# A change to a kernel

A Trainium2 kernel in raw Bass. Each change is traced through the code before it is run; then its result is given, and at the end why.

## The inputs

From the reference program:

~~~python
kernel_name = 'mk_decoder_preln_d1_seqx_r4_98bcc9'
~~~

The reference program's inputs, by name, type and shape:

~~~text
x: float32 [1, 2048, 256]
ctx_1024: float32 [1, 1601, 256]
L0_attn_Wq: float32 [256, 256]
L0_attn_Wk: float32 [256, 256]
L0_attn_Wv: float32 [256, 256]
L0_attn_Wo: float32 [256, 256]
L0_attn_Wg1: float32 [256, 16]
L0_attn_Wg2: float32 [16, 256]
L0_attn_norm_w: float32 [256]
L0_xattn_W_q: float32 [256, 256]
L0_xattn_b_q: float32 [256]
L0_xattn_W_k: float32 [256, 256]
L0_xattn_b_k: float32 [256]
L0_xattn_W_v: float32 [256, 256]
L0_xattn_b_v: float32 [256]
L0_xattn_W_o: float32 [256, 256]
L0_xattn_b_o: float32 [256]
L0_ffn_keys: float32 [16, 256]
L0_ffn_w1: float32 [16, 1024, 256]
L0_ffn_b1: float32 [16, 1024]
L0_ffn_w2: float32 [16, 256, 1024]
L0_ffn_b2: float32 [16, 256]
L0_ffn_rw: float32 [16, 256]
L0_ffn_rb: float32 [16]
~~~

## The kernel

This version passes the check below. Parts that the changes do not touch are left out, as marked.

~~~python
from contextlib import ExitStack
import numpy as np
import concourse.bass as bass
from concourse import mybir
ALU = mybir.AluOpType
ACT = mybir.ActivationFunctionType
F32 = mybir.dt.float32
BF16 = mybir.dt.bfloat16
U32 = mybir.dt.uint32
I32 = mybir.dt.int32
AX_X = mybir.AxisListType.X
P = 128
N = 2048
D = 256
KD = D // P
H = 16
HD = D // H
BLK = 512
NB = N // BLK
CH = 128
NC = BLK // CH
FT = 2 * D // P
HPT = H // FT
KEYS = 1601
KT = -(-KEYS // P)
# ... lines 26 to 28 left out
TOPK = 4
F = 1024
# ... lines 31 to 36 left out
def constants():
# ... lines 38 to 41 left out
    rope = np.ascontiguousarray(np.tile(both, (HPT, 1)).astype(np.float32))
# ... lines 43 to 61 left out
def decoder_layer(nc, d):
    with ExitStack() as ctx:
        def sb(name, shape, dt=F32):
            return ctx.enter_context(nc.sbuf_tensor(name, shape, dt))
        def sem(name):
            return ctx.enter_context(nc.semaphore(name))
        psum = ctx.enter_context(nc.psum_tensor("psum", [P, 8, BLK], F32))
        x_t = sb("x_t", [P, KD, N])
        const = sb("const", [P, 6, P])
        mean_w, ident, causal = const[:, 0, :], const[:, 1, :], const[:, 2, :]
        own_state, expert_no, head_rows, half_rows = const[:, 3, 0:64], const[:, 3, 64:64 + EXP], const[:, 3, 96:96 + HPT], const[:, 4, 0:2]
        eps_ln = sb("eps_ln", [P, 1])
        eps_rms = sb("eps_rms", [P, 1])
        ones = sb("ones", [P, BLK])
        cent = sb("cent", [P, KD, BLK])
        sq = sb("sq", [P, KD, BLK])
        lnv = sb("lnv", [P, BLK])
        rstd = sb("rstd", [P, BLK])
        xn = sb("xn", [P, KD, BLK])
        ld_x0, ld_x, ld_const, ld_rope, ld_aw, ld_xw, ld_ctx, out_done = (sem(s) for s in (
            "ld_x0", "ld_x", "ld_const", "ld_rope", "ld_aw", "ld_xw", "ld_ctx", "out_done"))
        set_up = sem("set_up")
# ... lines 84 to 98 left out
        SHIFT = NPR * HD
        assert SHIFT == 96
        kps, kk_in, kp0, kr0, kp1, kp2, k_out, k_sqd, k_lps, k_lmax, k_neg, ld_wk = (sem("k_" + n) for n in (
            "kps", "kk_in", "kp0", "kr0", "kp1", "kp2", "out", "sqd", "lps", "lmax", "neg", "ld_wk"))
        a_sems = []
        with ExitStack() as st, nc.Block() as block:
            def sba(name, shape, dt=F32):
                return st.enter_context(nc.sbuf_tensor(name, shape, dt))
            def sema(name):
# ... lines 108 to 125 stand in the diff
            g1 = sba("g1", [H, BLK])
            gs = sba("gs", [P, KD, BLK])
            kft = sba("kft", [P, 2, FT, P])
            am = sba("am", [P, 2, 4, FT, CH])
# ... lines 130 to 140 stand in the diff
            k_sq = xn[:, :, 0:KPART]
            minus = sba("minus", [P, BLK // 2], BF16)
            s_wos = sema("wos")
            s_mean = sema("mean"); s_cent = sema("cent"); s_sq = sema("sq"); s_var = sema("var")
# ... lines 145 to 151 stand in the diff
            s_ktp = sema("ktp"); s_kft = sema("kft"); s_aps = sema("aps"); s_am = sema("am")
            s_avr = sema("avr"); s_out = sema("out"); s_std = sema("std"); s_st = sema("st"); s_og = sema("og")
            s_osq = sema("osq"); s_ss = sema("ss"); s_lno = sema("lno"); s_ro = sema("ro"); s_on = sema("on")
            s_wps = sema("wps"); s_x1 = sema("x1")
            def k_bank(i, f):
                return 6 if i > 0 else 1 + f
# ... lines 158 to 160 left out
            def _(sp):
                sp.dma_start(const[:, :, :], d["const"]).then_inc(ld_const, 16)
                sp.dma_start(x_t[:, :, 0:BLK], d["x_t"][:, :, 0:BLK]).then_inc(ld_x0, 16)
                sp.dma_start(a_wk[:], d["a_wk"]).then_inc(ld_wk, 16)
                for dst, name in ((ctx_t, "ctx_t"), (x_wk, "x_wk"), (x_bk, "x_bk")):
                    sp.dma_start(dst[:], d[name]).then_inc(ld_ctx, 16)
                for dst, name in ((a_wv, "a_wv"), (a_wg1, "a_wg1"), (a_wq, "a_wq"), (a_wg2, "a_wg2"), (a_wo, "a_wo"), (a_nw, "a_nw")):
                    sp.dma_start(dst[:], d[name]).then_inc(ld_aw, 16)
                sp.dma_start(rope[:, :], d["rope"]).then_inc(ld_rope, 16)
                sp.dma_start(x_t[:, :, BLK:N], d["x_t"][:, :, BLK:N]).then_inc(ld_x, 16)
# ... lines 171 to 178 left out
                        sp.dma_start(k_dram[n].rearrange("(t p) n -> p t n", p=P)[:, :, i * KPART:(i + 1) * KPART],
                                     kp[:, n]).then_inc(k_out, 16)
            @block.gpsimd
# ... lines 182 to 189 stand in the diff
                        src = v_pl[:, 2 * u:2 * u + 2, 0:D].rearrange("p c (h e d) -> p c h e d", e=2, d=HD)
                        for c in range(2):
                            for e in range(2):
                                dst = v_hd[:, 2 * u + c].rearrange("p (h e) d -> p h e d", e=2)
                                pool.tensor_scalar(dst[:, :, e, HD * e:HD * e + HD], src[:, c, :, e, :], 1.0, 1.0,
                                                   ALU.mult, ALU.mult).then_inc(s_vhd, 1)
# ... lines 196 to 218 left out
            def _(act):
                def squares(b):
                    act.wait_ge(s_cent, b + 1)
# ... lines 222 to 260 stand in the diff
                        act.wait_ge(s_vhd, 8 * (i - 1) + 4 * u + 4)
                    act.activation(v_pl[:, 2 * u:2 * u + 2, 0:D], psum[:, 6 + u, :].rearrange("p (c n) -> p c n", c=2),
                                   ACT.Copy).then_inc(s_vpl, 1)
                def gate_low(i):
                    act.wait_ge(s_h1, i + 1)
                    act.activation(g1[:], psum[0:H, 6, :], ACT.Copy).then_inc(s_g1, 1)
                def gate_exp(i, t):
# ... lines 268 to 270 left out
                    act.activation(gs[:, t, :], psum[:, 6 + t, :], ACT.Exp, scale=-1.0).then_inc(s_eg, 1)
                def gate_log(i):
                    act.wait_ge(s_eg, KD * i + KD)
                    act.activation(gs[:], gs[:], ACT.Ln, bias=ones[:, 0:1]).then_inc(s_g2, 1)
                def gate(i):
                    act.wait_ge(s_g2, i + 1)
                    act.activation(gs[:], gs[:], ACT.Exp, scale=-1.0).then_inc(s_gs, 1)
                def turned_keys(i, c):
# ... lines 279 to 282 left out
                    act.activation(kft[:, c % 2], psum[:, 7, :].rearrange("p (f t) -> p f t", f=FT), ACT.Copy).then_inc(s_kft, 1)
                def context_keys(i):
                    for t in range(KD):
                        act.wait_ge(kps, KD * i + t + 1)
                        if i > 0 and t == 0:
                            act.wait_ge(k_lps, i)
                        act.activation(kk[:, t, i * KPART:(i + 1) * KPART], psum[:, 5 + t, 0:KPART], ACT.Identity,
                                       bias=x_bk[:, t:t + 1]).then_inc(kk_in, 1)
                        act.activation(k_sq[:, t], psum[:, 5 + t, 0:KPART], ACT.Square, bias=x_bk[:, t:t + 1]).then_inc(k_sqd, 1)
                act.preload_act_table_set("natural_log_exp_and_others")
                act.wait_ge(set_up, 6)
                squares(0)
                deviations(0)
# ... lines 296 to 335 stand in the diff
            @block.vector
# ... lines 337 to 350 stand in the diff
                    dve.tensor_scalar(dmx[:, f:f + 1], nbm[:, f:f + 1], ngm[:, f:f + 1], 0.0, ALU.subtract,
                                      ALU.min).then_inc(s_dmx, 1)
                    dve.wait_ge(s_dmx, n)
                    dve.tensor_tensor(ngm[:, f:f + 1], nbm[:, f:f + 1], ngm[:, f:f + 1], ALU.min).then_inc(s_ngm, 1)
# ... lines 355 to 382 stand in the diff
                    if n >= 2:
                        dve.wait_ge(s_avr, n - 1)
                    for u in range(2):
                        dve.tensor_tensor(am[:, c % 2, 2 * u:2 * u + 2].rearrange("p b f t -> p (b f) t"),
                                          psum[:, 1 + 2 * u:3 + 2 * u, :].rearrange("p b (f t) -> p (b f) t", f=FT),
                                          causal.unsqueeze(1).to_broadcast([P, 2 * FT, CH]), ALU.mult).then_inc(s_am, 1)
                def new_state(i, c):
                    n = NC * i + c + 1
                    dve.wait_ge(s_out, n)
                    dve.tensor_tensor(st_d[:], psum[:, 0, :].rearrange("p (f n) -> p f n", f=FT)[:, :, 0:64],
                                      own_state.unsqueeze(1).to_broadcast([P, FT, 64]), ALU.mult).then_inc(s_std, 1)
                    dve.wait_ge(s_std, n)
                    dve.wait_ge(s_st, (NC + 1) * i + c + 1)
                    dve.tensor_tensor(st8[:, (c + 1) % 2], st8[:, c % 2], st_d[:], ALU.add).then_inc(s_st, 1)
                def gated(i, c):
# ... lines 398 to 400 left out
                        dve.wait_ge(s_wps, KD * i)
                    dve.tensor_tensor(og[:, :, c * CH:(c + 1) * CH], psum[:, 5, 0:KD * CH].rearrange("p (k t) -> p k t", k=KD),
                                      gs[:, :, c * CH:(c + 1) * CH], ALU.mult).then_inc(s_og, 1)
# ... lines 404 to 410 stand in the diff
                        dve.tensor_tensor(x_t[:, t, i * BLK:(i + 1) * BLK], psum[:, 5 - 5 * t, :], x_t[:, t, i * BLK:(i + 1) * BLK],
                                          ALU.add).then_inc(s_x1, 1)
                def longest_key(i):
                    dve.wait_ge(k_lps, i + 1)
                    dve.tensor_reduce(k_len4[:, i:i + 1], psum[0:H, 0, 0:KPART], AX_X, ALU.max).then_inc(k_lmax, 1)
                dve.memset(eps_ln[:], LN_EPS).then_inc(set_up, 1)
                dve.memset(eps_rms[:], RMS_EPS).then_inc(set_up, 1)
                dve.memset(ones[:], 1.0).then_inc(set_up, 1)
                dve.memset(ngm[:], 0.0).then_inc(set_up, 1)
                dve.memset(zz[:, :, BLK - 1:BLK], 1.0).then_inc(set_up, 1)
                dve.wait_ge(set_up, 6)
                dve.memset(st8[:], 0.0).then_inc(s_wos, 1)
# ... lines 423 to 425 left out
                centred(0)
                normalised(0)
                dve.wait_ge(ld_aw, 16 * 6)
# ... lines 429 to 466 stand in the diff
                residual(NB - 1)
            @block.tensor
# ... lines 469 to 480 stand in the diff
                        mm = pe.matmul(psum[:, k_bank(i, f), :], a_wk[:, k, f * P:(f + 1) * P], xa[:, i % 2, k, :], start=k == 0, stop=k == KD - 1)
                    mm.then_inc(s_kps, 1)
                def queries(i, f):
                    for k in range(KD):
                        mm = pe.matmul(psum[:, 1 + f, :], a_wq[:, k, f * P:(f + 1) * P], xa[:, i % 2, k, :], start=k == 0, stop=k == KD - 1)
                    mm.then_inc(s_qps, 1)
                def value_rows(i, u):
                    for c in range(2):
                        for k in range(KD):
                            mm = pe.matmul(psum[:, 6 + u, c * D:(c + 1) * D], xa[:, i % 2, k, (2 * u + c) * CH:(2 * u + c + 1) * CH],
                                           a_wv[:, k, :], start=k == 0, stop=k == KD - 1)
                    mm.then_inc(s_vps, 1)
                def gate_low(i):
                    pe.wait_ge(s_vpl, 2 * i + 1)
                    for k in range(KD):
                        mm = pe.matmul(psum[0:H, 6, :], a_wg1[:, k, :], xa[:, i % 2, k, :], start=k == 0, stop=k == KD - 1)
# ... lines 497 to 513 stand in the diff
                    for t in range(KD):
                        for k in range(KD):
                            mm = pe.matmul(psum[:, 5 - 5 * t, :], a_wos[:, k, t * P:(t + 1) * P], og[:, k, :], start=k == 0, stop=k == KD - 1)
                        mm.then_inc(s_wps, 1)
# ... lines 518 to 524 stand in the diff
                    for f in range(FT):
                        if c == 0:
                            pe.wait_ge(s_qf, FT * i + f + 1)
                        for g in range(HPT):
                            r = slice(32 * g, 32 * g + 32)
                            mm = pe.matmul(psum[:, a_bank(g), f * CH:(f + 1) * CH], kf[r, i % 2, f, t], qc[r, f, t],
                                           start=True, stop=True, skip_group_check=True)
                    mm.then_inc(s_aps, 1)
                def turned_keys(i, c):
                    if c == 0:
                        pe.wait_ge(s_eg, KD * i + KD)
                    else:
                        pe.wait_ge(s_kft, NC * i + c)
                    for ff in range(FT):
                        mm = pe.transpose(psum[:, 7, ff * P:(ff + 1) * P], kf[:, i % 2, ff, c * CH:(c + 1) * CH], ident)
                    mm.then_inc(s_ktp, 1)
                def carried(i, c):
                    pe.wait_ge(s_st, (NC + 1) * i + c + 1)
# ... lines 543 to 546 left out
                    for ff in range(FT):
                        at = 64 * (ff % 2)
                        pe.matmul(psum[at:at + 64, 5, (ff // 2) * CH:(ff // 2 + 1) * CH], st8[:, c % 2, ff, :],
                                  qc[:, ff, c * CH:(c + 1) * CH], start=ff < 2, stop=False, skip_group_check=True)
                def outer(i, c):
                    pe.wait_ge(s_kft, NC * i + c + 1)
# ... lines 553 to 569 left out
                def context_keys(i):
                    for t in range(KD):
                        if i > 0:
                            pe.wait_ge(k_sqd, KD * (i - 1) + t + 1)
                        for k in range(KD):
                            mm = pe.matmul(psum[:, 5 + t, 0:KPART], x_wk[:, k, t * P:(t + 1) * P], ctx_t[:, k, i * KPART:(i + 1) * KPART],
                                           start=k == 0, stop=k == KD - 1)
                        mm.then_inc(kps, 1)
# ... lines 578 to 586 left out
                mean(0)
                variance(0)
                pe.wait_ge(ld_ctx, 16 * 3)
                context_keys(0)
                pe.wait_ge(ld_wk, 16)
# ... lines 592 to 602 stand in the diff
                    key_lengths(i)
                pe.wait_ge(ld_aw, 16 * 6)
                pe.wait_ge(k_lmax, NB)
                pe.wait_ge(s_wos, 2 + KD)
                pe.wait_ge(ld_x, 16)
# ... lines 608 to 647 stand in the diff
                        if c + 1 < NC:
                            scores(i, c + 1)
                out_norm(NB - 1)
# ... lines 651 to 658 left out
        s_qop = [sem("b_qop_%d" % g) for g in range(4)]
        def load_query_parts(sp, i, g):
            heads = slice(4 * g, 4 * g + 4)
            for r, n in enumerate(Q_PART):
                sp.dma_start(q_op[r * HD:(r + 1) * HD, heads],
                             q_dram[n].rearrange("(h j) n -> j h n", j=HD)[:, heads, bass.ds(i * BLK, BLK)]).then_inc(s_qop[g], 16)
# ... lines 665 to 669 left out
        with ExitStack() as st, nc.Block() as block:
# ... lines 671 to 682 left out
            k_row, vps, v_in, v_set, ld_bv = (sem("k_" + n) for n in ("row", "vps", "v_in", "v_set", "ld_bv"))
            s_mean, s_cent, s_sq, s_var, s_lnv, s_rstd, s_xn = (sem("q_" + n) for n in ("mean", "cent", "sq", "var", "lnv", "rstd", "xn"))
            s_bias, s_qps, s_qq, s_qp0, s_qr0, s_qp1, s_qp2 = (sem("q_" + n) for n in ("bias", "qps", "qq", "qp0", "qr0", "qp1", "qp2"))
            s_qsq, s_qlp, s_qlen, s_btop, s_lnb, s_shift, s_bmax, s_few, s_flag, s_qout, s_mout = (sem("q_" + n) for n in (
                "qsq", "qlp", "qlen", "btop", "lnb", "shift", "bmax", "few", "flag", "qout", "mout"))
            @block.sync
            def _(sp):
                sp.dma_start(x_bv[:], d["x_bv"].partition_broadcast(P)).then_inc(ld_bv, 16)
                sp.wait_ge(k_out, 16 + 16 * 3 * NB)
                for r, n in enumerate(K_PART):
                    sp.dma_start(k_op[r * HD:(r + 1) * HD], k_dram[n].rearrange("(h j) n -> j h n", j=HD)[:, :, 0:KEYS]).then_inc(k_row, 16)
# ... lines 694 to 713 left out
            def _(act):
                def squares(b):
                    act.wait_ge(s_cent, b + 1)
                    if b > 0:
                        act.wait_ge(s_var, b)
                    act.activation(sq[:], cent[:], ACT.Square).then_inc(s_sq, 1)
                def deviations(b):
                    act.wait_ge(s_var, b + 1)
                    act.activation(lnv[:], psum[:, 0, :], ACT.Ln, bias=eps_ln[:, 0:1]).then_inc(s_lnv, 1)
                    act.wait_ge(s_lnv, b + 1)
                    if b > 0:
                        act.wait_ge(s_xn, b)
                    act.activation(rstd[:], lnv[:], ACT.Exp, scale=-0.5).then_inc(s_rstd, 1)
                def queries(b):
                    for t in range(KD):
                        act.wait_ge(s_qps, KD * b + t + 1)
                        if b > 0 and t == 0:
                            act.wait_ge(s_qp2, b)
                        act.activation(qq[:, t, :], psum[:, 2 + t, :], ACT.Identity, bias=q_bias[:, t:t + 1],
                                       scale=float(HD) ** -0.5).then_inc(s_qq, 1)
                    act.wait_ge(s_qq, KD * b + KD)
                    if b > 0:
                        act.wait_ge(s_qlp, b)
                    act.activation(q_sq[:], qq[:], ACT.Square).then_inc(s_qsq, 1)
                def shifts(b):
                    act.wait_ge(s_btop, b + 1)
                    act.activation(q_len[:, b, :], q_len[:, b, :], ACT.Ln).then_inc(s_lnb, 1)
                    act.wait_ge(s_lnb, b + 1)
                    act.activation(shift[:, b, :], q_len[:, b, :], ACT.Exp, scale=0.5).then_inc(s_shift, 1)
# ... lines 743 to 754 left out
            def _(dve):
# ... lines 756 to 783 left out
                def values(kt):
                    rows = min(P, KEYS - kt * P)
# ... lines 786 to 822 left out
            def _(pe):
                def mean(b):
                    if b > 0:
                        pe.wait_ge(s_lnv, b)
                    for k in range(KD):
                        mm = pe.matmul(psum[:, 0, :], mean_w, x_t[:, k, b * BLK:(b + 1) * BLK], start=k == 0, stop=k == KD - 1)
                    mm.then_inc(s_mean, 1)
# ... lines 830 to 834 left out
                def queries(b):
                    pe.wait_ge(s_xn, b + 1)
                    if b > 0:
                        pe.wait_ge(s_qq, KD * b)
                    for t in range(KD):
                        for k in range(KD):
                            mm = pe.matmul(psum[:, 2 + t, :], x_wq[:, k, t * P:(t + 1) * P], xn[:, k, :], start=k == 0, stop=k == KD - 1)
                        mm.then_inc(s_qps, 1)
# ... lines 843 to 849 left out
                def values(kt):
                    rows = min(P, KEYS - kt * P)
# ... lines 852 to 940 left out
        with ExitStack() as st:
# ... lines 942 to 949 left out
            s_sc, s_ex, s_pv, s_os, s_dn, s_rd, s_odd, s_on, s_wps, s_x2 = (sem("b_" + n) for n in (
# ... lines 951 to 956 left out
            keys = sbb("keys", [P, KD, EXP])
# ... lines 958 to 969 left out
            top = sbb("top", [P, NC, 8])
# ... lines 971 to 973 left out
            wsum = sbb("wsum", [P, NC])
            oh = sbb("oh", [P, NC, TOPK, EXP])
# ... lines 976 to 980 left out
            slot = sbb("slot", [P, NC, TOPK])
            slot_i = sbb("slot_i", [P, NC, TOPK], I32)
            slot_t = sbb("slot_t", [P, NC, TOPK])
            entry = sbb("entry", [P, NC, TOPK, 2])
            need_i = sbb("need_i", [P, EXP], I32)
            need = sbb("need", [P, EXP])
# ... lines 987 to 999 stand in the diff
            w1 = arena[:, 0:2 * W1].rearrange("p (a n) -> p a n", a=2)
            w2 = arena[:, 2 * W1:2 * W1 + 2 * W2].rearrange("p (a f n) -> p a f n", a=2, f=FF)
# ... lines 1002 to 1019 left out
            def _(sp):
                sp.dma_start(keys[:], d["f_keys"]).then_inc(l_r, 16)
# ... lines 1022 to 1054 left out
                sp.wait_ge(s_etile, 18)
# ... lines 1056 to 1061 left out
                sp.wait_ge(s_scat, 16 * TT * TOPK)
# ... lines 1063 to 1073 left out
            def _(pool):
                pool.wait_ge(s_pad, 16)
                with pool.Fori(0, NB) as j:
                    rows = bass.ds(j * BLK, BLK)
                    pool.wait_ge(s_x2, KD * j + KD)
                    pool.tensor_copy(x2b, x_t[:, :, rows]).then_inc(s_x2b, 1)
                    pool.wait_ge(s_cent, j + 1)
                    pool.tensor_tensor(sq[:], cent[:], cent[:], ALU.mult).then_inc(s_pair, 1)
                    pool.wait_ge(s_pair, 2 * j + 1)
                    pool.tensor_tensor(sq[:, 0, :], sq[:, 0, :], sq[:, 1, :], ALU.add).then_inc(s_sq, 1)
                    pool.wait_ge(s_x2r, 2 * j + 2)
                    pool.dma_start(y_rows[rows].rearrange("(t p) c -> p t c", p=P), x2r).then_inc(s_yout, 16)
                    pool.wait_ge(s_xn, j + 1)
                    pool.tensor_tensor(sq[:], xn[:], xn[:], ALU.mult).then_inc(s_pair, 1)
                    pool.wait_ge(s_pair, 2 * j + 2)
                    pool.tensor_tensor(sq[:, 0, :], sq[:, 0, :], sq[:, 1, :], ALU.add).then_inc(s_xsq, 1)
# ... lines 1090 to 1092 left out
                    pool.dma_start(xn_rows[rows].rearrange("(t p) c -> p t c", p=P), xr).then_inc(s_xout, 16)
                    placed = pool.to_reg(7 * j + 7)
                    pool.wait_ge(s_pad, 16)
                    pool.wait_ge(s_slot, placed)
                    for c in range(NC):
                        for k in range(TOPK):
                            pool.indirect_dma_start(out=slot_rows, out_offset=bass.IndirectOffsetOnAxis(ap=slot_i[:, c, k:k + 1].bitcast(U32), axis=0),
                                                    in_=entry[:, c, k, :], in_offset=None).then_inc(s_scat, 16)
# ... lines 1101 to 1134 left out
            def _(act):
# ... lines 1136 to 1143 left out
                def steps(i, first):
                    for n in range(GR):
                        for e in range(2):
# ... lines 1147 to 1151 left out
                            rows = min(P, KEYS - (n % KT) * P)
# ... lines 1153 to 1163 left out
                def hidden(t, a):
                    for b in range(2):
                        act.wait_ge(s_hp, 2 * t + b + 1)
                        for f in range(FF // 2 * b, FF // 2 * (b + 1)):
                            act.activation(hid[:, a, f, :], psum[:, 2 * a + b, (f % 4) * P:(f % 4 + 1) * P], ACT.Gelu,
                                           bias=w1[:, a, KD * F + f:KD * F + f + 1]).then_inc(s_hid, 1)
# ... lines 1170 to 1176 left out
            def _(dve):
# ... lines 1178 to 1247 left out
                def entries(j):
# ... lines 1249 to 1260 left out
                    within = psum[:, 7, EXP * NC:2 * EXP * NC].rearrange("p (e t) -> p e t", e=EXP)
# ... lines 1262 to 1389 left out
            def _(pe):
                def scores(i, n):
                    g, kt = divmod(n, KT)
                    rows = min(P, KEYS - kt * P)
# ... lines 1394 to 1406 left out
                def weighted(i, n):
                    g, kt = divmod(n, KT)
                    rows = min(P, KEYS - kt * P)
# ... lines 1410 to 1427 left out
                def mean(j):
                    pe.wait_ge(s_x2, KD * j + KD)
                    for k in range(KD):
                        mm = pe.matmul(psum[:, 7, :], mean_w, x_t[:, k, bass.ds(j * BLK, BLK)], start=k == 0, stop=k == KD - 1)
                    mm.then_inc(s_mean, 1)
# ... lines 1433 to 1464 left out
                def counts(j):
                    pe.wait_ge(s_lg, j + 1)
                    pe.wait_ge(s_oh, 3 * j + 3)
                    picked = chosen[:].rearrange("p e t -> p (e t)")
                    pe.matmul(psum[:, 7, 0:EXP * NC], ones[:, 0:P], picked, start=True, stop=True)
                    pe.matmul(psum[:, 7, EXP * NC:2 * EXP * NC], causal, picked, start=True, stop=True).then_inc(s_cnt, 1)
# ... lines 1471 to 1545 left out
                pe.wait_ge(s_within, 5 * NB)
# ... lines 1547 to 1561 left out
                        gathered(t + 2)
                    second(t, t % 2, t // 2 + 1)
def layouts(i):
# ... lines 1565 to 1580 stand in the diff
        "x_wq": rows(i["L0_xattn_W_q"].T), "x_wk": rows(i["L0_xattn_W_k"].T), "x_wv": rows(i["L0_xattn_W_v"].T),
        "x_wo": paired(i["L0_xattn_W_o"].T), "x_bq": column(i["L0_xattn_b_q"]), "x_bk": column(i["L0_xattn_b_k"]),
        "x_bv": i["L0_xattn_b_v"].reshape(D), "x_bo": column(i["L0_xattn_b_o"]),
        "f_keys": rows(i["L0_ffn_keys"].T), "f_rw": rows(i["L0_ffn_rw"].T), "f_rb": i["L0_ffn_rb"].reshape(EXP),
        "f_b2": np.ascontiguousarray(i["L0_ffn_b2"]), "rconst": routing_constants(),
        "f_w1": np.concatenate([i["L0_ffn_w1"].transpose(0, 2, 1).reshape(EXP, KD, P, F).transpose(0, 2, 1, 3).reshape(EXP, P, KD * F),
                                i["L0_ffn_b1"].reshape(EXP, FF, P).transpose(0, 2, 1)], axis=2),
        "f_w2": np.ascontiguousarray(i["L0_ffn_w2"].transpose(0, 2, 1).reshape(EXP, FF, P, D).transpose(0, 2, 1, 3)),
# ... lines 1589 to 1604 left out
~~~

## The check

Each version is built for the chip and then run in the instruction-level simulator with its race detector on. The run must end, and the outputs must be finite and agree with the reference within bounds. A version can fail by a data race, a semaphore race, a deadlock, NaN or inf, wrong values, a read of memory that it has not written, or a refusal by the build. The simulator fills memory that was never written with NaN and refuses most reads of bytes that still belong to an earlier tile.

## Change 1, to the kernel above

~~~diff
--- before.py
+++ after.py
@@ -108,18 +108,21 @@
                 a_sems.append(nc.alloc_semaphore(name="a_" + name))
                 return a_sems[-1]
             rope = sba("rope", [P, N])
-            a_wq = sba("a_wq", [P, KD, 2 * D])
-            a_wk = sba("a_wk", [P, KD, 2 * D])
+            a_wq = sba("a_wq", [P, KD, D])
+            a_wk = sba("a_wk", [P, KD, D])
             a_wv = sba("a_wv", [P, KD, D])
             a_wo = sba("a_wo", [P, KD, D])
             a_wg1 = sba("a_wg1", [P, KD, H])
             a_wg2 = sba("a_wg2", [H, D])
             a_nw = sba("a_nw", [P, KD])
-            ek = sba("ek", [P, FT, BLK])
-            zz = sba("zz", [P, FT, BLK])
+            ek = sba("ek", [P, KD, BLK])
+            zz = sba("zz", [P, KD, BLK])
+            lno = sba("lno", [P, BLK])
+            rso = sba("rso", [P, BLK])
+            ekd = sba("ekd", [P, FT, BLK])
             kf = sba("kf", [P, 2, FT, BLK])
             xa = sba("xa", [P, 2, KD, BLK])
-            eq = sba("eq", [P, FT, BLK])
+            eq = sba("eq", [P, KD, BLK])
             qc = sba("qc", [P, FT, BLK])
             v_pl = sba("v_pl", [P, NC, D + 64])
             v_hd = sba("v_hd", [P, NC, H, 32])
@@ -130,11 +133,13 @@
             st8 = sba("st8", [P, 2, FT, 64])
             st_d = sba("st_d", [P, FT, 64])
             og = sba("og", [P, KD, BLK])
-            nbm = sba("nbm", [P, FT])
-            ngm = sba("ngm", [P, FT])
-            dmx = sba("dmx", [P, FT])
-            alp = sba("alp", [P, FT])
-            z0 = sba("z0", [P, FT])
+            nbm = sba("nbm", [P, KD])
+            ngm = sba("ngm", [P, KD])
+            dmx = sba("dmx", [P, KD])
+            alp = sba("alp", [P, KD])
+            alpd = sba("alpd", [P, KD, 2])
+            twice = [[HD * e + r % HD for r in range(32)] for e in range(2)]
+            z0 = sba("z0", [P, KD])
             a_wos = sba("a_wos", [P, KD, D])
             kk = sba("kk", [P, KD, KEYP])
             kp = sba("kp", [P, 3, KD, KPART], BF16)
@@ -145,7 +150,7 @@
             s_lnv = sema("lnv"); s_rstd = sema("rstd"); s_xn = sema("xn")
             s_kps = sema("kps"); s_nbm = sema("nbm"); s_dmx = sema("dmx"); s_ngm = sema("ngm")
             s_ek = sema("ek"); s_alp = sema("alp"); s_z0 = sema("z0"); s_zz = sema("zz"); s_kf = sema("kf")
-            s_qps = sema("qps"); s_eq = sema("eq"); s_qc = sema("qc"); s_rq = sema("rq"); s_lq = sema("lq"); s_rr = sema("rr")
+            s_qps = sema("qps"); s_eq = sema("eq"); s_qs = sema("qs"); s_qd = sema("qd"); s_ekd = sema("ekd"); s_ald = sema("ald"); s_rq = sema("rq"); s_lq = sema("lq"); s_rr = sema("rr")
             s_qf = sema("qf")
             s_vps = sema("vps"); s_vpl = sema("vpl"); s_vhd = sema("vhd")
             s_h1 = sema("h1"); s_g1 = sema("g1"); s_gps = sema("gps"); s_eg = sema("eg"); s_g2 = sema("g2"); s_gs = sema("gs")
@@ -182,8 +187,8 @@
             def _(pool):
                 def rotated_keys(i):
                     for f in range(FT):
-                        pool.wait_ge(s_ek, FT * i + f + 1)
-                        pool.tensor_tensor(kf[:, i % 2, f, :], ek[:, f, :], rope[:, i * BLK:(i + 1) * BLK], ALU.mult).then_inc(s_kf, 1)
+                        pool.wait_ge(s_ekd, FT * i + f + 1)
+                        pool.tensor_tensor(kf[:, i % 2, f, :], ekd[:, f, :], rope[:, i * BLK:(i + 1) * BLK], ALU.mult).then_inc(s_kf, 1)
                 def padded_values(i):
                     for u in range(2):
                         pool.wait_ge(s_vpl, 2 * i + u + 1)
@@ -222,39 +227,40 @@
                     act.activation(sq[:], cent[:], ACT.Square).then_inc(s_sq, 1)
                 def deviations(b):
                     act.wait_ge(s_var, b + 1)
-                    act.activation(lnv[:], psum[:, 7, :], ACT.Ln, bias=eps_ln[:, 0:1]).then_inc(s_lnv, 1)
+                    act.activation(lnv[:], psum[:, 4, :], ACT.Ln, bias=eps_ln[:, 0:1]).then_inc(s_lnv, 1)
                     act.wait_ge(s_lnv, b + 1)
-                    if b > 1:
-                        act.wait_ge(s_on, b - 1)
+                    if b > 0:
+                        act.wait_ge(s_xn, b)
                     act.activation(rstd[:], lnv[:], ACT.Exp, scale=-0.5).then_inc(s_rstd, 1)
                 def rms(i):
                     act.wait_ge(s_ss, i + 1)
-                    act.activation(lnv[:], psum[:, 0, :], ACT.Ln, bias=eps_rms[:, 0:1]).then_inc(s_lno, 1)
+                    act.activation(lno[:], psum[:, 0, :], ACT.Ln, bias=eps_rms[:, 0:1]).then_inc(s_lno, 1)
                     act.wait_ge(s_lno, i + 1)
-                    act.wait_ge(s_xn, min(i + 2, NB))
-                    act.activation(rstd[:], lnv[:], ACT.Exp, scale=-0.5).then_inc(s_ro, 1)
+                    if i > 0:
+                        act.wait_ge(s_on, i)
+                    act.activation(rso[:], lno[:], ACT.Exp, scale=-0.5).then_inc(s_ro, 1)
                 def out_squares(i):
                     act.wait_ge(s_og, NC * i + NC)
-                    act.activation(sq[:], og[:], ACT.Square).then_inc(s_osq, 1)
-                def exp_keys(i, f):
-                    act.wait_ge(s_ngm, FT * i + f + 1)
-                    if i > 0:
-                        act.wait_ge(s_zz, FT * (i - 1) + f + 1)
-                        act.wait_ge(s_kf, FT * (i - 1) + f + 1)
-                    act.activation(ek[:, f, :], psum[:, k_bank(i, f), :], ACT.Exp, bias=ngm[:, f:f + 1]).then_inc(s_ek, 1)
-                    if f == FT - 1:
+                    act.activation(xn[:], og[:], ACT.Square).then_inc(s_osq, 1)
+                def exp_keys(i, t):
+                    act.wait_ge(s_ngm, KD * i + t + 1)
+                    if i > 0:
+                        act.wait_ge(s_zz, KD * (i - 1) + t + 1)
+                        act.wait_ge(s_ekd, FT * (i - 1) + 2 * t + 2)
+                    act.activation(ek[:, t, :], psum[:, k_bank(i, t), :], ACT.Exp, bias=ngm[:, t:t + 1]).then_inc(s_ek, 1)
+                    if t == KD - 1:
                         act.activation(alp[:], dmx[:], ACT.Exp).then_inc(s_alp, 1)
-                def exp_queries(i, f):
-                    act.wait_ge(s_qps, FT * i + f + 1)
-                    if i > 0:
-                        act.wait_ge(s_qf, FT * (i - 1) + f + 1)
-                    act.activation(eq[:, f, :], psum[:, 1 + f, :], ACT.Exp, scale=-1.0).then_inc(s_eq, 1)
-                def inverse(i, f):
-                    n = FT * i + f + 1
+                def exp_queries(i, t):
+                    act.wait_ge(s_qps, KD * i + t + 1)
+                    if i > 0:
+                        act.wait_ge(s_qd, FT * (i - 1) + 2 * t + 2)
+                    act.activation(eq[:, t, :], psum[:, 1 + t, :], ACT.Exp, scale=-1.0).then_inc(s_eq, 1)
+                def inverse(i, t):
+                    n = KD * i + t + 1
                     act.wait_ge(s_rq, n)
-                    act.activation(eq[:, f, :], eq[:, f, :], ACT.Ln).then_inc(s_lq, 1)
+                    act.activation(eq[:, t, :], eq[:, t, :], ACT.Ln).then_inc(s_lq, 1)
                     act.wait_ge(s_lq, n)
-                    act.activation(eq[:, f, :], eq[:, f, :], ACT.Exp, scale=-1.0).then_inc(s_rr, 1)
+                    act.activation(eq[:, t, :], eq[:, t, :], ACT.Exp, scale=-1.0).then_inc(s_rr, 1)
                 def plain_values(i, u):
                     act.wait_ge(s_vps, 2 * i + u + 1)
                     if i > 0:
@@ -296,40 +302,34 @@
                 act.wait_ge(ld_ctx, 16 * 3)
                 context_keys(0)
                 exp_keys(0, 0)
+                context_keys(1)
                 exp_keys(0, 1)
-                context_keys(1)
-                exp_keys(0, 2)
-                exp_keys(0, 3)
                 for i in range(2, NB):
                     context_keys(i)
                 for i in range(NB):
                     more = i + 1 < NB
                     if i > 0:
                         out_squares(i - 1)
+                    exp_queries(i, 0)
+                    exp_queries(i, 1)
                     plain_values(i, 0)
+                    inverse(i, 0)
                     plain_values(i, 1)
+                    inverse(i, 1)
+                    if more:
+                        squares(i + 1)
                     if i > 0:
                         rms(i - 1)
                     gate_low(i)
                     if more:
-                        squares(i + 1)
-                    exp_queries(i, 0)
-                    exp_queries(i, 1)
-                    inverse(i, 0)
-                    if more:
                         deviations(i + 1)
-                    inverse(i, 1)
-                    exp_queries(i, 2)
                     gate_exp(i, 0)
                     gate_exp(i, 1)
-                    inverse(i, 2)
-                    exp_queries(i, 3)
                     gate_log(i)
-                    inverse(i, 3)
                     gate(i)
                     for c in range(NC):
                         turned_keys(i, c)
-                        if more:
+                        if more and c < KD:
                             exp_keys(i + 1, c)
                 out_squares(NB - 1)
                 rms(NB - 1)
@@ -337,14 +337,14 @@
             def _(dve):
                 def centred(b):
                     dve.wait_ge(s_mean, b + 1)
-                    dve.tensor_tensor(cent[:], x_t[:, :, b * BLK:(b + 1) * BLK], psum[:, 7:8, :].to_broadcast([P, KD, BLK]),
+                    dve.tensor_tensor(cent[:], x_t[:, :, b * BLK:(b + 1) * BLK], psum[:, 3:4, :].to_broadcast([P, KD, BLK]),
                                       ALU.subtract).then_inc(s_cent, 1)
                 def normalised(b):
                     dve.wait_ge(s_rstd, b + 1)
                     dve.wait_ge(s_cent, b + 1)
                     dve.tensor_tensor(xa[:, b % 2], cent[:], rstd[:].unsqueeze(1).to_broadcast([P, KD, BLK]), ALU.mult).then_inc(s_xn, 1)
                 def key_maximum(i, f):
-                    n = FT * i + f + 1
+                    n = KD * i + f + 1
                     dve.wait_ge(s_kps, n)
                     dve.tensor_reduce(nbm[:, f:f + 1], psum[:, k_bank(i, f), :], AX_X, ALU.max, negate=True).then_inc(s_nbm, 1)
                     dve.wait_ge(s_nbm, n)
@@ -355,28 +355,45 @@
                 def carried_sum(i):
                     dve.wait_ge(s_alp, i + 1)
                     if i > 0:
-                        dve.wait_ge(s_zz, FT * i)
+                        dve.wait_ge(s_zz, KD * i)
                     dve.tensor_tensor(z0[:], zz[:, :, BLK - 1], alp[:], ALU.mult).then_inc(s_z0, 1)
                     dve.wait_ge(s_z0, i + 1)
+                def doubled_keys(i, f):
+                    t, e = divmod(f, 2)
+                    dve.wait_ge(s_ek, KD * i + t + 1)
+                    if i > 0:
+                        dve.wait_ge(s_kf, FT * (i - 1) + f + 1)
+                    dve.stream_shuffle(ekd[:, f, :], ek[:, t, :], twice[e]).then_inc(s_ekd, 1)
                 def key_sums(i, f):
-                    dve.wait_ge(s_ek, FT * i + f + 1)
+                    dve.wait_ge(s_ek, KD * i + f + 1)
                     dve.tensor_tensor_scan(zz[:, f, :], ones[:], ek[:, f, :], z0[:, f:f + 1], ALU.mult, ALU.add).then_inc(s_zz, 1)
                 def carried_state(i):
                     if i > 0:
                         dve.wait_ge(s_st, (NC + 1) * i)
-                    dve.tensor_tensor(st8[:, 0], st8[:, 0], alp[:].unsqueeze(2).to_broadcast([P, FT, 64]), ALU.mult).then_inc(s_st, 1)
-                def rotated_queries(i, f):
-                    n = FT * i + f + 1
+                    for e in range(2):
+                        dve.stream_shuffle(alpd[:, :, e], alp[:], twice[e]).then_inc(s_ald, 1)
+                    dve.wait_ge(s_ald, 2 * i + 2)
+                    dve.tensor_tensor(st8[:, 0], st8[:, 0], alpd[:].rearrange("p t e -> p (t e)").unsqueeze(2).to_broadcast([P, FT, 64]),
+                                      ALU.mult).then_inc(s_st, 1)
+                def divisors(i, t):
+                    n = KD * i + t + 1
                     dve.wait_ge(s_eq, n)
-                    dve.tensor_tensor(qc[:, f, :], psum[:, 1 + f, :], rope[:, i * BLK:(i + 1) * BLK], ALU.mult).then_inc(s_qc, 1)
                     dve.wait_ge(s_zz, n)
-                    dve.scalar_tensor_tensor(out=eq[:, f, :], in0=eq[:, f, :], scalar=1.0, in1=zz[:, f, :],
+                    dve.scalar_tensor_tensor(out=eq[:, t, :], in0=eq[:, t, :], scalar=1.0, in1=zz[:, t, :],
                                              op0=ALU.add, op1=ALU.mult).then_inc(s_rq, 1)
-                def scaled_queries(i, f):
-                    n = FT * i + f + 1
+                def scaled_queries(i, t):
+                    n = KD * i + t + 1
                     dve.wait_ge(s_rr, n)
-                    dve.wait_ge(s_qc, n)
-                    dve.tensor_tensor(qc[:, f, :], qc[:, f, :], eq[:, f, :], ALU.mult).then_inc(s_qf, 1)
+                    dve.tensor_tensor(eq[:, t, :], psum[:, 1 + t, :], eq[:, t, :], ALU.mult).then_inc(s_qs, 1)
+                def doubled_queries(i, t):
+                    dve.wait_ge(s_qs, KD * i + t + 1)
+                    for e in range(2):
+                        dve.stream_shuffle(qc[:, 2 * t + e, :], eq[:, t, :], twice[e]).then_inc(s_qd, 1)
+                def rotated_queries(i, t):
+                    for e in range(2):
+                        f = 2 * t + e
+                        dve.wait_ge(s_qd, FT * i + f + 1)
+                        dve.tensor_tensor(qc[:, f, :], qc[:, f, :], rope[:, i * BLK:(i + 1) * BLK], ALU.mult).then_inc(s_qf, 1)
                 def masked(i, c):
                     n = NC * i + c
                     dve.wait_ge(s_aps, n + 1)
@@ -404,7 +421,7 @@
                 def normed(i):
                     dve.wait_ge(s_ro, i + 1)
                     dve.wait_ge(s_og, NC * i + NC)
-                    dve.tensor_tensor(og[:], og[:], rstd[:].unsqueeze(1).to_broadcast([P, KD, BLK]), ALU.mult).then_inc(s_on, 1)
+                    dve.tensor_tensor(og[:], og[:], rso[:].unsqueeze(1).to_broadcast([P, KD, BLK]), ALU.mult).then_inc(s_on, 1)
                 def residual(i):
                     for t in range(KD):
                         dve.wait_ge(s_wps, KD * i + t + 1)
@@ -429,38 +446,48 @@
                 for k in range(KD):
                     dve.tensor_scalar(a_wos[:, k, :], a_wo[:, k, :], a_nw[:, k:k + 1], None, ALU.mult).then_inc(s_wos, 1)
                 dve.wait_ge(s_wos, 2 + KD)
-                for f in range(FT):
-                    key_maximum(0, f)
-                for i in range(NB):
-                    longest_key(i)
+                key_maximum(0, 0)
+                longest_key(0)
+                key_maximum(0, 1)
+                doubled_keys(0, 0)
+                doubled_keys(0, 1)
+                longest_key(1)
+                doubled_keys(0, 2)
+                doubled_keys(0, 3)
+                longest_key(2)
+                longest_key(3)
                 dve.wait_ge(ld_rope, 16)
                 dve.wait_ge(ld_x, 16)
                 for i in range(NB):
                     more = i + 1 < NB
                     carried_sum(i)
-                    for f in range(FT):
-                        key_sums(i, f)
+                    for t in range(KD):
+                        key_sums(i, t)
+                    divisors(i, 0)
+                    divisors(i, 1)
                     carried_state(i)
-                    if i > 0:
-                        normed(i - 1)
                     if more:
                         centred(i + 1)
+                    scaled_queries(i, 0)
+                    doubled_queries(i, 0)
+                    scaled_queries(i, 1)
                     rotated_queries(i, 0)
+                    if i > 0:
+                        normed(i - 1)
+                    doubled_queries(i, 1)
                     rotated_queries(i, 1)
                     if more:
                         normalised(i + 1)
-                    rotated_queries(i, 2)
-                    scaled_queries(i, 0)
-                    scaled_queries(i, 1)
-                    rotated_queries(i, 3)
-                    scaled_queries(i, 2)
-                    scaled_queries(i, 3)
                     if i > 0:
                         residual(i - 1)
                     for c in range(NC):
                         masked(i, c)
                         if more:
-                            key_maximum(i + 1, c)
+                            if c < KD:
+                                key_maximum(i + 1, c)
+                            else:
+                                doubled_keys(i + 1, 2 * c - 4)
+                                doubled_keys(i + 1, 2 * c - 3)
                         new_state(i, c)
                         gated(i, c)
                 normed(NB - 1)
@@ -469,12 +496,12 @@
             def _(pe):
                 def mean(b):
                     for k in range(KD):
-                        mm = pe.matmul(psum[:, 7, :], mean_w, x_t[:, k, b * BLK:(b + 1) * BLK], start=k == 0, stop=k == KD - 1)
+                        mm = pe.matmul(psum[:, 3, :], mean_w, x_t[:, k, b * BLK:(b + 1) * BLK], start=k == 0, stop=k == KD - 1)
                     mm.then_inc(s_mean, 1)
                 def variance(b):
                     pe.wait_ge(s_sq, b + 1)
                     for k in range(KD):
-                        mm = pe.matmul(psum[:, 7, :], mean_w, sq[:, k, :], start=k == 0, stop=k == KD - 1)
+                        mm = pe.matmul(psum[:, 4, :], mean_w, sq[:, k, :], start=k == 0, stop=k == KD - 1)
                     mm.then_inc(s_var, 1)
                 def keys(i, f):
                     for k in range(KD):
@@ -497,17 +524,14 @@
                     mm.then_inc(s_h1, 1)
                 def gate_high(i):
                     pe.wait_ge(s_g1, i + 1)
-                    if i + 1 < NB:
-                        pe.wait_ge(s_lnv, i + 2)
-                    else:
-                        pe.wait_ge(s_vpl, 2 * i + 2)
+                    pe.wait_ge(s_vpl, 2 * i + 2)
                     for t in range(KD):
                         pe.matmul(psum[:, 6 + t, :], a_wg2[:, t * P:(t + 1) * P], g1[:], start=True, stop=True).then_inc(s_gps, 1)
                 def out_norm(i):
                     pe.wait_ge(s_osq, i + 1)
                     pe.wait_ge(s_std, NC * i + NC)
                     for k in range(KD):
-                        mm = pe.matmul(psum[:, 0, :], mean_w, sq[:, k, :], start=k == 0, stop=k == KD - 1)
+                        mm = pe.matmul(psum[:, 0, :], mean_w, xn[:, k, :], start=k == 0, stop=k == KD - 1)
                     mm.then_inc(s_ss, 1)
                 def output(i):
                     pe.wait_ge(s_on, i + 1)
@@ -518,7 +542,10 @@
                 def scores(i, c):
                     t = slice(c * CH, (c + 1) * CH)
                     if c == 0:
-                        pe.wait_ge(s_qc, FT * i + FT)
+                        pe.wait_ge(s_qs, KD * i + KD)
+                        if i + 1 < NB:
+                            pe.wait_ge(s_cent, i + 2)
+                            pe.wait_ge(s_lnv, i + 2)
                         pe.wait_ge(s_kf, FT * i + FT)
                     else:
                         pe.wait_ge(s_am, 2 * (NC * i + c))
@@ -592,11 +619,9 @@
                 pe.wait_ge(set_up, 6)
                 pe.wait_ge(s_xn, 1)
                 keys(0, 0)
-                keys(0, 1)
                 key_lengths(0)
                 context_keys(1)
-                keys(0, 2)
-                keys(0, 3)
+                keys(0, 1)
                 key_lengths(1)
                 for i in range(2, NB):
                     context_keys(i)
@@ -608,40 +633,36 @@
                 for i in range(NB):
                     more = i + 1 < NB
                     if i > 0:
-                        pe.wait_ge(s_ek, FT * i + FT)
-                        pe.wait_ge(s_kft, NC * i)
-                    else:
-                        pe.wait_ge(s_lnv, 1)
-                    value_rows(i, 0)
-                    value_rows(i, 1)
-                    if i > 0:
-                        out_norm(i - 1)
-                    gate_low(i)
-                    if more:
-                        pe.wait_ge(s_vpl, 2 * i + 2)
-                        mean(i + 1)
-                    if i > 0:
                         pe.wait_ge(s_am, 2 * NC * i)
                     else:
-                        pe.wait_ge(s_ek, FT)
+                        pe.wait_ge(s_ek, KD)
                     queries(i, 0)
                     queries(i, 1)
                     if more:
+                        mean(i + 1)
+                    if i > 0:
+                        pe.wait_ge(s_ek, KD * i + KD)
+                        pe.wait_ge(s_kft, NC * i)
+                    value_rows(i, 0)
+                    value_rows(i, 1)
+                    if i > 0:
+                        out_norm(i - 1)
+                    if more:
                         variance(i + 1)
-                    queries(i, 2)
+                    gate_low(i)
                     gate_high(i)
-                    queries(i, 3)
                     if i > 0:
                         output(i - 1)
                     scores(i, 0)
                     for c in range(NC):
                         turned_keys(i, c)
                         carried(i, c)
-                        if more:
+                        if more and c < KD:
                             if c == 0:
                                 pe.wait_ge(s_xn, i + 2)
+                                pe.wait_ge(s_eg, KD * i + KD)
                             else:
-                                pe.wait_ge(s_ek, FT * (i + 1) + c)
+                                pe.wait_ge(s_ek, KD * (i + 1) + c)
                             keys(i + 1, c)
                         outer(i, c)
                         values(i, c)
@@ -987,13 +1008,13 @@
             ends = sbb("ends", [P, EXP])
             jump = sbb("jump", [P, TILES])
             cmp_e = pr[:, 0].rearrange("p j n -> p (j n)")[:, 0:TILES * EXP].rearrange("p (t e) -> p t e", e=EXP)
+            nc.clear_and_free_semaphores(a_sems)
             l_r, s_set, s_pad, s_zout, s_cps, s_pre = (sem("r_" + n) for n in ("ld", "set", "pad", "zout", "cps", "pre"))
             s_mean, s_cent, s_sq, s_var, s_lnv, s_rstd, s_xn, s_xsq, s_lps, s_lg = (sem("r_" + n) for n in (
                 "mean", "cent", "sq", "var", "lnv", "rstd", "xn", "xsq", "lps", "lg"))
             s_x2b, s_x2p, s_x2r, s_yout, s_xtp, s_xr, s_xout = (sem("r_" + n) for n in ("x2b", "x2p", "x2r", "yout", "xtp", "xr", "xout"))
             s_top, s_gap, s_exp, s_oh, s_wsum, s_entry, s_cnt, s_within, s_slot, s_scat, s_etile, s_pair = (sem("r_" + n) for n in (
                 "top", "gap", "exp", "oh", "wsum", "entry", "cnt", "within", "slot", "scat", "etile", "pair"))
-            nc.clear_and_free_semaphores(a_sems)
             def seme(name):
                 return sem("e_" + name)
             W1, W2 = KD * F + FF, FF * D
@@ -1565,16 +1586,15 @@
     rope, const = constants()
     def rows(w):
         return np.ascontiguousarray(w.reshape(-1, P, w.shape[-1]).transpose(1, 0, 2))
-    def doubled(w):
-        w = w.reshape(D, H, 1, HD)
-        return rows(np.concatenate([w, w], axis=2).reshape(D, 2 * D))
+    def interleaved(w):
+        return rows(w.reshape(D, KD, 2, HPT, HD).transpose(0, 1, 3, 2, 4).reshape(D, D))
     def column(v):
         return np.ascontiguousarray(v.reshape(-1, P).T)
     def paired(w):
         return rows(w.reshape(KD, 2, 4, HD, w.shape[-1]).transpose(0, 2, 1, 3, 4).reshape(D, w.shape[-1]))
     return {
         "x_t": rows(i["x"][0].T), "const": const, "rope": rope,
-        "a_wq": doubled(i["L0_attn_Wq"]), "a_wk": doubled(i["L0_attn_Wk"]), "a_wv": rows(i["L0_attn_Wv"]),
+        "a_wq": interleaved(i["L0_attn_Wq"]), "a_wk": interleaved(i["L0_attn_Wk"]), "a_wv": rows(i["L0_attn_Wv"]),
         "a_wo": rows(i["L0_attn_Wo"]), "a_wg1": rows(i["L0_attn_Wg1"]), "a_wg2": np.ascontiguousarray(i["L0_attn_Wg2"]),
         "a_nw": column(i["L0_attn_norm_w"]),
         "ctx_t": rows(np.pad(i["ctx_1024"][0].T, ((0, 0), (0, KEYP - KEYS)))),
~~~

### Trace

1. The diff in order.
 - `a_wq`, `a_wk`, `ek`, `zz`, `eq` shrink to KD = 2 tiles. New buffers are `lno`, `rso`, `ekd` [P,4,512] and `alpd` [P,2,2], plus the mask list `twice`.
 - `s_qc` goes; `s_qs`, `s_qd`, `s_ekd`, `s_ald` come.
 - Pool reads `ekd` instead of `ek`.
 - ACT: variance is read from bank 4, `rms` uses `lno`/`rso`, `out_squares` writes `xn`, and the order is new.
 - DVE: mean is read from bank 3, four `stream_shuffle` uses appear, and query scaling is split.
 - PE: mean goes to bank 3, variance to bank 4; two key and two query tiles; new waits.
 - `clear_and_free_semaphores(a_sems)` moves up; host weights become `interleaved`.

2. Layout. HD = 16, FT = 4, HPT = 4. `interleaved` puts head 8t+4e+g at column 128t+32g+16e. `twice[e]` gives row r of each 32-row quadrant source row 16e + r%16. So `ekd[:, 2t+e]`, quadrant g, holds head 8t+4e+g = 4f+g twice. The old `doubled` put head h at column 32h, that is tile h//4, quadrant h%4: the same place. `alpd[:, :, e]` flattened as `(t e)` has index 2t+e = f, so `carried_state` matches too. The values agree, and no shuffle crosses a quadrant.

3. Arithmetic. Old: q·rope·1/((1+exp(-q))·zz). New: `scaled_queries` forms q·inverse in `eq`, the shuffle copies it to `qc`, then rope multiplies. The scan and the maximum are per partition, so doubling after them changes nothing.

4. Operand legality. `stream_shuffle` is a VectorE operation; the Trainium skill's VectorE page lists STREAM_SHUFFLE with fp32 SBUF at 1×. All sources and destinations are SBUF fp32. `scaled_queries` and `centred` have one PSUM input each, within the skill's PSUM limit. Pool still touches SBUF only.

5. Can banks 3 and 4 collide with scores, which `masked` reads from banks 1 to 4? For i = 1, PE waits `s_am` ≥ 8 before `queries(1,0)`, so all masks of i = 0 have been read before `mean(2)` writes bank 3 and `variance(2)` bank 4. In the other direction `scores(1,0)` waits `s_cent` ≥ 3 and `s_lnv` ≥ 3: both readers are finished. For i = 3 there is no mean and no need for the waits. For i = 0, `s_xn` ≥ 1 covers the readers of block 0. Closed.

6. Banks 1 and 2. `scores` waits `s_qs` ≥ 2i+2, the last reader; `exp_queries` lies earlier in the chain eq, rq, lq, rr. `queries(0)` waits `s_ek` ≥ 2, after `key_maximum` and `exp_keys` on k_bank 1+f. Closed.

7. Banks 6 and 7. `value_rows(0)` lost `s_lnv` ≥ 1, which concerned the reader of variance when variance lived in bank 7; `s_xn` ≥ 1 before `keys(0,0)` covers that reader anyway. Bank 6 from `context_keys(3)` is covered by `k_lmax` ≥ 4, which follows those squares. For i = 1, `s_ek` ≥ 4 covers the key tiles in bank 6 and `s_kft` ≥ 4 the turned keys in bank 7. `gate_high` waits `s_vpl` ≥ 2i+2 and `s_g1`. `keys(i+1,0)` waits `s_eg` ≥ 2i+2, and `keys(i+1,1)` waits `s_ek` ≥ 2(i+1)+1. All readers are covered.

8. Start-up order. PE: keys(0,0), key_lengths(0), context_keys(1), keys(0,1). ACT: context_keys(0), exp_keys(0,0), context_keys(1), exp_keys(0,1). DVE: key_maximum(0,0), longest_key(0), key_maximum(0,1), doubled_keys 0 and 1, longest_key(1), doubled 2 and 3. Exp(0,0) needs only the first maximum; ACT context_keys(1) needs `k_lps` ≥ 1, issued before; doubled 2 needs `s_ek` ≥ 2, supplied by exp_keys(0,1). The waits inside `key_lengths` are left out; every printed producer precedes its consumer.

9. Does iteration i = 1 deadlock? PE does queries, mean(2), value_rows, out_norm(0), variance(2), gate_low, gate_high, output(0), scores. ACT does out_squares(0), exp_queries, plain/inverse pairs, squares(2), rms(0), gate_low, deviations(2). DVE does sums, divisors, carried_state, centred(2), scaled, normed(0), normalised(2), residual(0). Variance(2) needs squares(2), which needs centred(2), which needs mean(2), already issued. Rms(0) needs out_norm(0), before variance. Normed(0) needs rms(0), and squares(2) before it needs only centred(2), earlier on DVE. Output(0) needs normed(0). No cycle.

10. The chunk loop. exp_keys(i+1,0) and (i+1,1) run at c = 0, 1; DVE doubles tiles 0,1 at c = 2 and 2,3 at c = 3. `doubled_keys(2, f)` waits `s_kf` ≥ 4+f+1, rotated keys of block 1, already required by `scores(1,0)`. `exp_keys(2,t)` waits `s_ekd` ≥ 4+2t+2, reached in iteration 0. At the last block `more` is false and nothing extra is counted.

11. Reuse in SBUF.
 - `eq`: `exp_queries` waits `s_qd` for both shuffles.
 - `qc`: the shuffle follows `s_out` of the last chunk on DVE, and PE's reads of `qc` in `scores` and `carried` precede `outer`; the skill says matmuls complete in program order.
 - `alp`: rewritten only after `s_ngm` of the next block, later on DVE than `carried_state`'s shuffle.
 - `alpd`: read after `s_ald` ≥ 2i+2. `qc` is read after `s_qd`. The skill's warning that same-engine read-after-write needs a semaphore is met.
 - `rstd`: waits `s_xn`; `rso`: waits `s_on` ≥ i.
 - `sq`: the previous `variance` is behind `s_var` waited by `deviations`.

12. `xn` now holds both `k_sq` and the output squares. First `out_squares(0)` waits `s_og` ≥ 4, long after PE's `k_lmax` ≥ 4 wait, which covers the reads for key lengths. `out_squares(i)` follows ACT's own `s_ss` wait in `rms(i-1)`, so `out_norm(i-1)` has read it.

13. Space and semaphores. Per partition: −4 KiB weights, −12 KiB for `ek`, `zz`, `eq`, +4 KiB for `lno` and `rso`, +8 KiB `ekd`: a fall. Three more semaphores exist in phase one and are still held through phase two; the full count cannot be formed. The earlier clear lets the `r_` names reuse the freed numbers, and no printed instruction lies between old and new place. Any ordering emitted by the clear itself is not printed.

14. Weighing. No printed line produces a fault. The riskiest access is mean and variance in banks 3 and 4 beside the scores; `s_am` on one side and `s_cent`, `s_lnv` on the other close it. What remains is the semaphore total and the moved clear. The forecast is a pass.

Verdict before the run: it passes the check (chance of passing: 79 in 100).

### Result

The version failed with a semaphore race.

~~~text
SemaphoreRace: SP (I-2927) increments semaphore 121:r_ld from 0 to 16 but is not ordered after Pool (I-2923), which cleared it: on hardware the increment may land before that and be discarded.
~~~

## Trying a fix

SP increments number 121, `r_ld`, from 0 to 16 in I-2927; Pool cleared it in I-2923. The moved `nc.clear_and_free_semaphores(a_sems)` now precedes the `r_` names, so `l_r` takes a freed number. SP's load `keys` increments it without waiting for Pool's clear. The other `r_` names are allocated after it too. A repair must give them numbers the clear does not touch: the clear goes back behind them. That alone holds three more semaphores, since `s_qc` went and four came, and likely motivated the move. Waits of DVE or ACT on their own steps can share: `s_ald` with `s_z0` (3i+1, 3i+3), `s_dmx` with `s_nbm` (2n-1, 2n), `s_lq` with `s_rr` (2n-1, 2n). That restores the earlier total.

~~~diff
--- before.py
+++ after.py
@@ -149,7 +149,7 @@
             s_mean = sema("mean"); s_cent = sema("cent"); s_sq = sema("sq"); s_var = sema("var")
             s_lnv = sema("lnv"); s_rstd = sema("rstd"); s_xn = sema("xn")
-            s_kps = sema("kps"); s_nbm = sema("nbm"); s_dmx = sema("dmx"); s_ngm = sema("ngm")
+            s_kps = sema("kps"); s_nbm = sema("nbm"); s_ngm = sema("ngm")
             s_ek = sema("ek"); s_alp = sema("alp"); s_z0 = sema("z0"); s_zz = sema("zz"); s_kf = sema("kf")
-            s_qps = sema("qps"); s_eq = sema("eq"); s_qs = sema("qs"); s_qd = sema("qd"); s_ekd = sema("ekd"); s_ald = sema("ald"); s_rq = sema("rq"); s_lq = sema("lq"); s_rr = sema("rr")
+            s_qps = sema("qps"); s_eq = sema("eq"); s_qs = sema("qs"); s_qd = sema("qd"); s_ekd = sema("ekd"); s_rq = sema("rq"); s_rr = sema("rr")
             s_qf = sema("qf")
             s_vps = sema("vps"); s_vpl = sema("vpl"); s_vhd = sema("vhd")
@@ -259,6 +259,6 @@
                     n = KD * i + t + 1
                     act.wait_ge(s_rq, n)
-                    act.activation(eq[:, t, :], eq[:, t, :], ACT.Ln).then_inc(s_lq, 1)
-                    act.wait_ge(s_lq, n)
+                    act.activation(eq[:, t, :], eq[:, t, :], ACT.Ln).then_inc(s_rr, 1)
+                    act.wait_ge(s_rr, 2 * n - 1)
                     act.activation(eq[:, t, :], eq[:, t, :], ACT.Exp, scale=-1.0).then_inc(s_rr, 1)
                 def plain_values(i, u):
@@ -348,8 +348,8 @@
                     dve.wait_ge(s_kps, n)
                     dve.tensor_reduce(nbm[:, f:f + 1], psum[:, k_bank(i, f), :], AX_X, ALU.max, negate=True).then_inc(s_nbm, 1)
-                    dve.wait_ge(s_nbm, n)
+                    dve.wait_ge(s_nbm, 2 * n - 1)
                     dve.tensor_scalar(dmx[:, f:f + 1], nbm[:, f:f + 1], ngm[:, f:f + 1], 0.0, ALU.subtract,
-                                      ALU.min).then_inc(s_dmx, 1)
-                    dve.wait_ge(s_dmx, n)
+                                      ALU.min).then_inc(s_nbm, 1)
+                    dve.wait_ge(s_nbm, 2 * n)
                     dve.tensor_tensor(ngm[:, f:f + 1], nbm[:, f:f + 1], ngm[:, f:f + 1], ALU.min).then_inc(s_ngm, 1)
                 def carried_sum(i):
@@ -358,5 +358,5 @@
                         dve.wait_ge(s_zz, KD * i)
                     dve.tensor_tensor(z0[:], zz[:, :, BLK - 1], alp[:], ALU.mult).then_inc(s_z0, 1)
-                    dve.wait_ge(s_z0, i + 1)
+                    dve.wait_ge(s_z0, 3 * i + 1)
                 def doubled_keys(i, f):
                     t, e = divmod(f, 2)
@@ -372,6 +372,6 @@
                         dve.wait_ge(s_st, (NC + 1) * i)
                     for e in range(2):
-                        dve.stream_shuffle(alpd[:, :, e], alp[:], twice[e]).then_inc(s_ald, 1)
-                    dve.wait_ge(s_ald, 2 * i + 2)
+                        dve.stream_shuffle(alpd[:, :, e], alp[:], twice[e]).then_inc(s_z0, 1)
+                    dve.wait_ge(s_z0, 3 * i + 3)
                     dve.tensor_tensor(st8[:, 0], st8[:, 0], alpd[:].rearrange("p t e -> p (t e)").unsqueeze(2).to_broadcast([P, FT, 64]),
                                       ALU.mult).then_inc(s_st, 1)
@@ -384,5 +384,5 @@
                 def scaled_queries(i, t):
                     n = KD * i + t + 1
-                    dve.wait_ge(s_rr, n)
+                    dve.wait_ge(s_rr, 2 * n)
                     dve.tensor_tensor(eq[:, t, :], psum[:, 1 + t, :], eq[:, t, :], ALU.mult).then_inc(s_qs, 1)
                 def doubled_queries(i, t):
@@ -1009,5 +1009,4 @@
             jump = sbb("jump", [P, TILES])
             cmp_e = pr[:, 0].rearrange("p j n -> p (j n)")[:, 0:TILES * EXP].rearrange("p (t e) -> p t e", e=EXP)
-            nc.clear_and_free_semaphores(a_sems)
             l_r, s_set, s_pad, s_zout, s_cps, s_pre = (sem("r_" + n) for n in ("ld", "set", "pad", "zout", "cps", "pre"))
             s_mean, s_cent, s_sq, s_var, s_lnv, s_rstd, s_xn, s_xsq, s_lps, s_lg = (sem("r_" + n) for n in (
@@ -1016,4 +1015,5 @@
             s_top, s_gap, s_exp, s_oh, s_wsum, s_entry, s_cnt, s_within, s_slot, s_scat, s_etile, s_pair = (sem("r_" + n) for n in (
                 "top", "gap", "exp", "oh", "wsum", "entry", "cnt", "within", "slot", "scat", "etile", "pair"))
+            nc.clear_and_free_semaphores(a_sems)
             def seme(name):
                 return sem("e_" + name)
~~~

The `r_` names again take numbers outside the cleared set, as in the passing version, so SP's load cannot race with Pool's clear. Phase one holds 49 printed semaphores instead of 52, so the total equals the old one. Each shared semaphore has one incrementing engine, and every later increment follows the counted ones. The new risk is a use of a shared name in left-out lines, or a phase-one fault that the first message hid; both look small. Chance of passing: 86 in 100.

The patched version passed the check.

The pass confirms that the restored clear ends the race and that the shared counts hold; neither part ran alone, so the need for the sharing is unproven. "A repair must give them numbers the clear does not touch" overstates: ordering the increments and waits after the clear would serve. "Waits of DVE or ACT on their own steps can share" does not fit every shared wait: `dve.wait_ge(s_rr, 2 * n)` is DVE's wait on ACT's step, and it holds because only ACT increments `s_rr` and its later increments come after the counted ones. The patch cures the fault, giving up the earlier clear and three separate names. It was not run on a chip.

## Why change 1 failed

An increment of a cleared semaphore must be ordered after the clear; the message states this. The skill's architecture page supports it: each engine has its own instruction stream, and engines synchronize only through semaphores. Before the change all 35 `r_` names were allocated ahead of the free, so none could receive a freed number. A chip could be harmed too: if the 16 is discarded, a full-count wait on `l_r` would not be met (not run).

The trace in hindsight. Step 13 went wrong. It wrote that "The earlier clear lets the `r_` names reuse the freed numbers, and no printed instruction lies between old and new place." The first half names the mechanism; the second tests the wrong thing. What moved was the order of allocation against the free, so the question was which engine first increments each reused number, and what orders it after the clear. The printed `sp.dma_start(keys[:], d["f_keys"]).then_inc(l_r, 16)`, first in SP's function and without a wait, answers it for `l_r`. Pool's `pool.wait_ge(s_pad, 16)` orders only Pool.

The step also left open whether the clear carries an ordering of its own, and step 14 forecast a pass all the same. Its sentence "No printed line produces a fault" is false: that printed load is the racing increment. Step 14 listed "the moved clear" as a remainder, yet called the bank 3 and 4 accesses the riskiest, although step 5 had closed those. The totals in step 13, three more semaphores and a net fall in space, recount correctly; the patched version takes those three semaphores back. Step 1 miscounts: the diff adds `stream_shuffle` in three places (`doubled_keys`, `carried_state`, `doubled_queries`), not four, though nothing in the verdict rests on it.

To carry over. When a clear-and-free of semaphores moves above later allocations, take each name that may now get a freed number, find its first increment and first wait on each engine, and look for what orders them after the clear; a DMA issued first from another engine, with no wait or barrier before it, has nothing.
